# A change to a kernel

A Trainium2 kernel in raw Bass. Each change is traced through the code before it is run; then its result is given, and at the end why.

## The inputs

From the reference program:

~~~python
kernel_name = 'mk_adaln_d1_jaxref_r4_25defa'
_drawn_inputs = setup_inputs
def setup_inputs(seed: int=0):
    np.random.seed(seed)
    _w = jnp.asarray
    def _L0_attn_setup():
        import jax, jax.numpy as jnp
        import numpy as np
        B, S, D = (2, 512, 256)
        H = 16
        HD = D // H
        WINDOW = 128
        SCALE = HD ** (-0.5)
        def _local_mask(seq_len):
            idx = jnp.arange(seq_len)
            band = jnp.abs(idx[:, None] - idx[None, :]) <= WINDOW // 2
            return jnp.where(band, 0.0, -jnp.inf).astype(jnp.float32)
        key = jax.random.key(seed)
        ks = jax.random.split(key, 5)
        x = jax.random.normal(ks[0], (B, S, D), dtype=jnp.float32)
        w_qkv = jax.random.normal(ks[1], (D, 3 * D), dtype=jnp.float32) * D ** (-0.5)
        b_qkv = jax.random.normal(ks[2], (3 * D,), dtype=jnp.float32) * 0.02
        w_out = jax.random.normal(ks[3], (D, D), dtype=jnp.float32) * D ** (-0.5)
        b_out = jax.random.normal(ks[4], (D,), dtype=jnp.float32) * 0.02
        return {'x': x, 'w_qkv': w_qkv, 'b_qkv': b_qkv, 'w_out': w_out, 'b_out': b_out}
    _L0_attn_in = _L0_attn_setup()
    def _L0_ffn_setup():
        import jax, jax.numpy as jnp
        import numpy as np
        B, S, H, I = (2, 512, 256, 128)
        E, K, G, TG = (64, 8, 8, 4)
        SCALE = 2.5
        CAP = 256
        key = jax.random.key(seed)
        ks = jax.random.split(key, 6)
        hidden_states = jax.random.normal(ks[0], (B, S, H), jnp.float32)
        gate_w = jax.random.normal(ks[1], (E, H), jnp.float32) * 0.02
        gate_bias = jax.random.normal(ks[2], (E,), jnp.float32) * 0.02
        w_gate = jax.random.normal(ks[3], (E, H, I), jnp.float32) * (1.0 / np.sqrt(H))
        w_up = jax.random.normal(ks[4], (E, H, I), jnp.float32) * (1.0 / np.sqrt(H))
        w_down = jax.random.normal(ks[5], (E, I, H), jnp.float32) * (1.0 / np.sqrt(I))
        return {'hidden_states': hidden_states, 'gate_w': gate_w, 'gate_bias': gate_bias, 'w_gate': w_gate, 'w_up': w_up, 'w_down': w_down}
    _L0_ffn_in = _L0_ffn_setup()
    _L0_c = _w((lambda *s: np.random.randn(*s).astype(np.float32) * 0.05)(8, 256))
    _L0_wmod = _w((lambda *s: np.random.randn(*s).astype(np.float32) * 0.05)(256, 6 * 256) * 256 ** (-0.5))
    _d = {'L0_attn_x': _L0_attn_in['x'], 'L0_attn_w_qkv': _L0_attn_in['w_qkv'], 'L0_attn_b_qkv': _L0_attn_in['b_qkv'], 'L0_attn_w_out': _L0_attn_in['w_out'], 'L0_attn_b_out': _L0_attn_in['b_out'], 'L0_ffn_gate_w': _L0_ffn_in['gate_w'], 'L0_ffn_gate_bias': _L0_ffn_in['gate_bias'], 'L0_ffn_w_gate': _L0_ffn_in['w_gate'], 'L0_ffn_w_up': _L0_ffn_in['w_up'], 'L0_ffn_w_down': _L0_ffn_in['w_down'], 'L0_c': _L0_c, 'L0_wmod': _L0_wmod}
    _x0 = _d['L0_attn_x']
    _d['L0_attn_x'] = jax.random.normal(jax.random.fold_in(jax.random.key(seed), 1), (8, 512, 256), dtype=_x0.dtype)
    del _x0
    return _d
def setup_inputs(seed=0):
    import zlib
    import numpy as np
    out = dict(_drawn_inputs(seed))
    spreads = {}
    factors = {'L0_attn_b_qkv': 4.962, 'L0_attn_b_out': 5.555}
    for name, (base, spread) in spreads.items():
        noise = np.random.default_rng([zlib.crc32(name.encode()), seed]).standard_normal(out[name].shape)
        drawn = base * np.exp(spread * noise) if base else spread * noise
        out[name] = jnp.asarray(drawn.astype(out[name].dtype))
    for name, factor in factors.items():
        out[name] = (out[name] * factor).astype(out[name].dtype)
    return out
~~~

## The kernel

This version passes the check below. Parts that the changes do not touch are left out, as marked.

~~~python
from contextlib import ExitStack
import concourse.bass as bass
from concourse import mybir
F32 = mybir.dt.float32
BF16 = mybir.dt.bfloat16
F16 = mybir.dt.float16
I32 = mybir.dt.int32
I16 = mybir.dt.int16
U32 = mybir.dt.uint32
ALU = mybir.AluOpType
ACT = mybir.ActivationFunctionType
AX_X = mybir.AxisListType.X
P = 128
B, S, D = 8, 512, 256
H, HD, BAND = 16, 16, 64
E, K, G, TG = 64, 8, 8, 4
CAP, I = 256, 128
N = B * S
T = S // P
C = D // P
U = T + 1
KW = S + 2 * BAND
QUADS, HQ = H // 4, 4
SLOTS = QUADS * U
EG = E // G
SCALE = float(HD) ** -0.5
EPS = 1e-5
ROUTE_SCALE = 2.5
HW = D + E + 4
IDCOL = D + E
SLOTROWS = E * CAP
BEHIND = float(1 << 19)
NEG = -1e30
TAKEN = -3e38
PAIRS = [(0, 0), (0, 1), (1, 0), (1, 1), (0, 2), (2, 0)]
MROW = len(PAIRS) * HD
KROWS = MROW + 2
NPT = 4
TURN = (0, 2, 1, 3)
PER = dict(
    xn=T, mcol=1, stats=T, aggr=T, rstd=4, hTp=C, hT=C, proj=4, part=12, sub=8, vp=3, v=3, Sp=8 * QUADS, smax=2 * 8 * QUADS, m2=2 * QUADS, mTp=QUADS, mT=QUADS, STp=10 * QUADS,
    exp=10 * QUADS, pv=10 * QUADS, oTs=QUADS, oTp=QUADS, rec=QUADS, on=QUADS,
    onTp=C, onT=C, op=2, t1=2, x1=2, xs=1, stats2=T, aggr2=T, rstd2=8, xn2=T, h2=4, h2Tp=C, h2T=C,
    lg=1, ex=1, route=38, pre=T + 1, idc=1, cntp=1, key=2, near=T,
    qk_ld=192, qk_ld1=192, mrow_ld=64, c_ld=32, x1_st=16,
)
AT = dict(
    load_x=(-14,),
    stats=(-15, -11),
    a_rstd=(-10,),
    a_norm=(-8,),
    a_mod=(-9,),
    hT=(-4, -3),
    proj=(-2, 1, 4, 7),
    sub=(-1, 0, 2, 3, 5, 6, 8, 9),
    part=(-2, -1, 0, 1, 2, 3, 4, 5, 6, 7, 8, 9),
    store=(3, 8, 9, 10),
    stack=(8, 13),
    v=(13, 14, 15),
    zero=(3,),
)
BEHIND_IT = dict(
    onT=(2, 3),
    op=(4, 6),
    x1=(4, 6),
    x1_store=(14,),
    xs=(10,),
# ... lines 68 to 157 left out
HALVES = (slice(0, T // 2), slice(T // 2, T))
# ... lines 159 to 164 left out
def build(nc, x, w_qkv, b_qkv, w_out, b_out, gate_w, gate_bias, w_gate, w_up, w_down, c, wmod, out):
    with ExitStack() as ctx:
# ... lines 167 to 181 left out
        def after(eng, name, bt, k, apart=False):
# ... lines 183 to 214 left out
        s_fg = sem("gate_rows_loaded")
# ... lines 216 to 219 left out
        ACCROWS = N + CAP
# ... lines 221 to 227 left out
        parts_d = [dram(f"parts_d{i}", [2, 3, D, S], BF16) for i in range(2)]
        mod_d = dram("mod_d", [B, 5, D])
        slots_d = dram("slots_d", [SLOTROWS, HW])
        acc_d = [dram(f"acc_d{i}", [ACCROWS, D]) for i in range(3)]
# ... lines 232 to 236 left out
        before = sb("before", [P, P], BF16)
# ... lines 238 to 241 left out
        token = sb("token", [P, N // P], I32)
# ... lines 243 to 261 left out
        parts = sb("parts", [P, 4, 3, S], BF16)
        Qs, Ks, Va = [], [], []
        for i in range(2):
            Qs.append(sb(f"Qs{i}", [P, H, S], BF16))
# ... lines 266 to 272 left out
        OTs = sb("OTs", [P, S])
        rec = sb("rec", [P, T, HQ])
        on = sb("on", [P, T, D])
        onT = sb("onT", [P, C, S])
# ... lines 277 to 285 left out
        H2 = [sb(f"H2_{i}", [P, T, HW]) for i in range(2)]
        dest = [sb(f"dest{i}", [P, T, K], U32) for i in range(2)]
        blank = sb("blank", [P, 2, 4, HW])
# ... lines 289 to 293 left out
        sfc = sb("sfc", [P, T * G, EG])
        tmp = sb("tmp", [P, T * G, EG])
        rep = sb("rep", [P, T * G, EG])
        pairs = sb("pairs", [P, 6, T * G, 4])
        gs = sb("gs", [P, 4, T * G])
        cmp1 = sb("cmp1", [P, T, G, G])
        cmp2 = sb("cmp2", [P, T, G, G])
        top8 = sb("top8", [P, T, 8])
        selb = sb("selb", [P, T * E], BF16)
        wsum = sb("wsum", [P, 3, T])
        Spre = sb("Spre", [P, T + 1, E], BF16)
        minus = sb("minus", [P, 2, P], BF16)
        bvw = rep[:, :, :].rearrange("p g e -> p (g e)").rearrange("p (c n) -> p c n", c=C)
        wm = Qs[1][:, 0:2 * B - 4, :].rearrange("p h n -> p (h n)").bitcast(F32).rearrange("p (c n) -> p c n", c=C)
        gw = on[0:E, 0, :]
        cin = xc[0:B, 0, :]
        sil = x1[0:B, 0:3, :]
        gates = onT[0:B, :, :].rearrange("b i (k d) -> b i k d", k=2)
        att.close()
        moe = ExitStack()
        sb = lambda name, shape, dt=F32: sbt(moe, name, shape, dt)
        NW, NX, NY = 36, 12, 6
        WEIGHTS_BEHIND = 19
        sb("beyond_parameters", [P, 7656])
        wgu, wd = [], []
        for i in range(NW):
            wgu.append(sb(f"wgu{i}", [P, 2, C, I]))
            wd.append(sb(f"wd{i}", [P, D]))
        xg = [sb(f"xg{i}", [P, 2, HW]) for i in range(NX)]
        xgT = [sb(f"xgT{i}", [P, C, CAP]) for i in range(2)]
        sg = [sb(f"sg{i}", [P, CAP]) for i in range(2)]
        hm = [sb(f"hm{i}", [P, CAP]) for i in range(2)]
        ys = [sb(f"ys{i}", [P, 2, D]) for i in range(NY)]
        moe.close()
        end = ExitStack()
        sb = lambda name, shape, dt=F32: sbt(end, name, shape, dt)
        fg = sb("fg", [P, B, D])
        sb("beyond_the_start", [P, 7656 - B * D])
        NF = 8
        f2 = [sb(f"f2_{i}", [P, T, D]) for i in range(B)]
        fa = [sb(f"fa{i}", [P, 2, T, D]) for i in range(NF)]
        end.close()
        eng_moe = dict(
            w_ld=[sem(f"weights_loaded{i}") for i in range(NW)],
            x_ld=[sem(f"slots_loaded{i}") for i in range(NX)],
            y_st=[sem(f"rows_added{i}") for i in range(NY)],
            xTp=sem("rows_turned"), xTc=sem("first_features_kept"), xTd=sem("second_features_kept"), gp=sem("gate_up_made"),
            sg=sem("silu_done"),
            hm=sem("hidden_done"), yp=sem("expert_out_made"), yc=sem("expert_out_scaled"),
            f2_ld=sem("third_sums_loaded"),
            f_ld=[sem(f"sums_loaded{i}") for i in range(NF)], fsum=sem("last_sums"),
            f_st=sem("out_stored"),
        )
        mo = eng_moe
        ACC = [e % 3 if e < 54 else e % 2 for e in range(E)]
        NCONST = 29
        NSET = 4
        BLANKS = 32
        BLANK_AT = {0: [0, 0, 1, 1, 2, 2, 3, 4, 5, 14, 15, 16, 17, 18], 1: [0, 1, 2, 3, 4, 5, 6, 7, 8, 13, 14, 15]}
        BLANKS_FIRST = BLANKS - sum(len(v) for v in BLANK_AT.values())
        FILLS = {3: [0, 1], 4: [2, 3], 0: [4, 5], 1: [6, 7], 2: []}
        LATE = dict(onT=(bA, bST[0]), op=(bST[1], bO), h2T=(bA, bST[0]), lg=(bC, bS[0]), cnt=(bT, bS[1]))
        LATE_ROUTE = PER["route"] - 2 * (T // 2)
        empty_rows = slots_d.rearrange("(h p q e) c -> h q p (e c)", h=2, p=P, e=4)
        def blank_rows(eng, n):
            h, q = divmod(n, BLANKS // 2)
            eng.dma_start(empty_rows[h, q], blank[:, h].rearrange("p e c -> p (e c)")).then_inc(s_blank_st, 16)
        FIRST = (bS[0], bS[1], bST[0], bST[1])
        def sub_no(bt, j, k):
            return (4 * (j // 2) + 2 * k + j % 2 if bt.b <= 1 else 2 * j + k) + 1
        def stage(bt, j):
            return bC if bt.b == 1 and j % 2 else bA
        def load_side(eng, bt, half, which):
            heads = slice(half * H // 2, (half + 1) * H // 2)
            rows = slice(half * P, (half + 1) * P)
            stack, lo = ((Qs, 0), (Ks, BAND))[which]
            for n, pair in enumerate(PAIRS):
                src = parts_d[bt.par][which, pair[which], rows, :].rearrange("(h d) s -> d h s", d=HD)
                eng.dma_start(stack[bt.par][n:MROW:len(PAIRS), heads, lo:lo + S], src
                              ).then_inc(sems[("qk_ld", "qk_ld1")[half]], 16)
        def rows_added(eng, e):
            eng.wait_ge(mo["y_st"][e % NY], 32 * (e // NY + 1))
        block = ctx.enter_context(nc.Block())
        def ahead_of(now, nxt, g, u):
            q = g + 1 + (u >= U - 2)
            return (now, q) if q < QUADS else (nxt, q - QUADS)
        def batches(body):
            for b in range(B):
                body(batch(b - 1) if b > 0 else None, batch(b), batch(b + 1) if b < B - 1 else None)
        @block.sync
        def _(sp):
            bc = lambda ap, n: ap.rearrange("(o d) -> o d", o=1).to_broadcast([P, n])
            sp.dma_start(cin, c[:, :]).then_inc(s_cin, 16)
# ... lines 387 to 403 left out
            for i in range(2):
                sp.dma_start(Ks[i][MROW:KROWS, :, :].rearrange("a h (r n) -> a (h r) n", n=P),
                             onesb[0:2, :].unsqueeze(1).to_broadcast([2, H * KW // P, P])).then_inc(s_ones, 16)
            def zero_acc(bt):
                i = slice(bt.b, bt.b + 1)
                if bt.b == 0:
                    sp.dma_start(acc_d[0][N:ACCROWS, :].rearrange("(p r) d -> p (r d)", p=P), zero[:, 0:CAP * D // P]
                                 ).then_inc(s_zero, 16)
                for k in range(1, 3):
                    for h in range(2):
                        dst = acc_d[k].rearrange("r d -> (r d)").rearrange("(b h p n) -> b h p n", b=B, h=2, p=P)[i, h]
# ... lines 415 to 419 left out
            def load_x(bt):
                after(sp, "xn", bt, 0)
                row = x[bass.ds(bt.b, 1)] if not isinstance(bt.b, int) else x[bt.b:bt.b + 1]
                sp.dma_start(xt[:], row.rearrange("o (t p) d -> p (o t) d", p=P)).then_inc(x_ld[bt.par], 16)
            def load_c(bt):
                after(sp, "h2", bt, 0)
                after(sp, "xs", bt, 0)
                i = bass.ds(bt.b, 1) if not isinstance(bt.b, int) else slice(bt.b, bt.b + 1)
                sp.dma_start(xc[:], x[i].rearrange("o (t p) d -> p (o t) d", p=P)).then_inc(sems["c_ld"], 16)
                sp.dma_start(mr[:], mod_d[i, 0:4, :].rearrange("o k d -> o (k d)").to_broadcast([P, 4 * D])
# ... lines 430 to 459 left out
                        store_parts(bt, j)
                    for bt, k in steps("stack", now, slot):
                        after(sp, "exp", now, 2 * slot)
                        load_stack(bt, k)
                    for _ in at("zero", slot):
                        zero_acc(now)
                    for bt, _ in behind("x1_store", now, slot):
                        store_x1(bt)
                    if not nxt and slot >= 1:
                        early_w(now, slot)
            def early_w(now, slot):
                if slot == 1:
                    after(sp, "pv", now, 0)
                    after(sp, "vp", Batch(now.b + 1, 0, 0), 0)
                    for j in range(4):
                        parts_stored(sp, now.b, j)
                after(sp, "exp", now, 2 * slot)
                load_w(slice(slot - 1, slot), slot - 1)
            def store_x1(bt):
                after(sp, "xs", bt, 1)
                sp.dma_start(acc_d[0][bt.b * S:(bt.b + 1) * S, :].rearrange("(t p) d -> p t d", p=P), x1[:]
                             ).then_inc(sems["x1_st"], 16)
            def store_mod():
                sp.wait_ge(s_v0, 10)
                sp.dma_start(mod_d[:, 0:5:4, :], gates[:, 0, :, :]).then_inc(s_mod_st, 16)
                sp.dma_start(mod_d[:, 3, :], sil[:, 2, :]).then_inc(s_mod_st, 16)
                sp.dma_start(mod_d[:, 1:3, :], gates[:, 1, :, :]).then_inc(s_mod_st, 16)
            first = batch(0)
            for j in range(4):
                store_parts(first, j)
                if j == 1:
                    load_stack(first, 0, range(1))
            load_stack(first, 1)
            batches(body)
            last = batch(B - 1)
            load_c(last)
            rows = slots_d.rearrange("(h p e) c -> p h e c", h=2, p=P)
            def load_f2():
                rows_added(sp, max(e for e in range(E) if ACC[e] == 2))
                for b in range(B):
                    sp.dma_start(f2[b][:], acc_d[2][b * S:(b + 1) * S, :].rearrange("(p t) d -> p t d", p=P)
                                 ).then_inc(mo["f2_ld"], 16)
            def load_slots(e):
                if e >= NX:
                    rows_added(sp, e - NX)
                sp.dma_start(xg[e % NX][:], rows[:, :, e, :]).then_inc(mo["x_ld"][e % NX], 16)
            after(sp, "pv", batch(B), 0)
            for n in range(WEIGHTS_BEHIND, NW):
                load_w(slice(n, n + 1), n)
            store_x1(last)
            for i in range(2):
                sp.wait_ge(sent[i], 16 * T * K * B // 2)
            for e in range(NX):
                load_slots(e)
            for e in range(E):
                if NX <= e + 8 < E:
                    load_slots(e + 8)
                if e + NW < E:
                    sp.wait_ge(mo["yp"], e + 1)
                    load_w(slice(e + NW, e + NW + 1), e)
                if e == E - 5:
                    load_f2()
            sp.dma_start(fg[:], mod_d[:, 4, :].unsqueeze(0).to_broadcast([P, B, D])).then_inc(s_fg, 16)
            for e in range(E - NY, E):
                rows_added(sp, e)
            def load_f(i, n):
                for k in range(2):
                    sp.dma_start(fa[n][:, k], acc_d[k][0:N, :].rearrange("(b p t) d -> b p t d", b=B, p=P)[i]
                                 .rearrange("o p t d -> p (o t) d")).then_inc(mo["f_ld"][n], 16)
            def store_f(i, n):
                sp.dma_start(out[i].rearrange("o (p t) d -> p (o t) d", p=P), fa[n][:, 0]).then_inc(mo["f_st"], 16)
            for b in range(B):
                if b >= NF:
                    sp.wait_ge(mo["f_st"], 16 * (b - NF + 1))
                load_f(slice(b, b + 1), b % NF)
                if b >= NF - 1:
                    sp.wait_ge(mo["fsum"], 3 * (b - NF + 2))
                    store_f(slice(b - NF + 1, b - NF + 2), (b + 1) % NF)
            for b in range(B - NF + 1, B):
                sp.wait_ge(mo["fsum"], 3 * (b + 1))
                store_f(slice(b, b + 1), b % NF)
            sp.wait_ge(mo["f_st"], 16 * B)
        @block.gpsimd
        def _(pool):
            gp = nc.gpsimd
            n = [0]
            last_slot = pool.to_reg(SLOTROWS - 1)
            last_acc = pool.to_reg(ACCROWS - 1)
            def const(ins):
                ins.then_inc(s_const, 1)
                n[0] += 1
                pool.wait_ge(s_const, n[0])
            const(gp.memset(half_c[:], -0.5))
            const(gp.memset(ident[:], 0.0))
            const(gp.affine_select(out=ident[:], in_=ident[:], compare_op=ALU.not_equal, fill=1.0, base=0,
                                   pattern=[[-1, P]], channel_multiplier=1))
            const(gp.tensor_copy(identb[:], ident[:]))
            const(gp.tensor_scalar(minus[:, 0, :], ident[:], -1.0 / SCALE, None, ALU.mult))
            const(gp.tensor_scalar(minus[:, 1, :], ident[:], -1.0, None, ALU.mult))
            pool.wait_ge(s_blank, 1)
            gp.iota(blank[:, :, :, IDCOL].bitcast(I32), pattern=[[P, 2], [0, 4]], base=N, channel_multiplier=1).then_inc(s_blank, 1)
            def a_rstd(bt):
                after(pool, "aggr", bt, T)
                after(pool, "xn", bt, 0)
                gp.tensor_scalar(ve[:], mv[:, :, 1], EPS, None, ALU.add).then_inc(sems["rstd"], 1)
                after(pool, "rstd", bt, 1)
                gp.tensor_tensor(rs[:], ve[:], half_c[:], ALU.pow).then_inc(sems["rstd"], 1)
                gp.tensor_scalar(nmean[:], mv[:, :, 0], -1.0, None, ALU.mult).then_inc(sems["rstd"], 1)
                after(pool, "rstd", bt, 3)
                gp.tensor_tensor(nmean[:], nmean[:], rs[:], ALU.mult).then_inc(sems["rstd"], 1)
            def c_rstd(bt, half):
                ts = HALVES[half]
                after(pool, "aggr2", bt, ts.stop)
                after(pool, "xn2", bt, 0)
                gp.tensor_scalar(ve2[:, ts], mv2[:, ts, 1], EPS, None, ALU.add).then_inc(sems["rstd2"], 1)
                after(pool, "rstd2", bt, 4 * half + 1)
                gp.tensor_tensor(rs2[:, ts], ve2[:, ts], half_c[:, ts], ALU.pow).then_inc(sems["rstd2"], 1)
                gp.tensor_scalar(nmean2[:, ts], mv2[:, ts, 0], -1.0, None, ALU.mult).then_inc(sems["rstd2"], 1)
                after(pool, "rstd2", bt, 4 * half + 3)
                gp.tensor_tensor(nmean2[:, ts], nmean2[:, ts], rs2[:, ts], ALU.mult).then_inc(sems["rstd2"], 1)
            def send(bt, i):
# ... lines 581 to 593 left out
                pool.indirect_dma_start(
                    out=slots_d[:, :], in_=H2[bt.par][:, t, :], in_offset=None,
                    out_offset=bass.IndirectOffsetOnAxis(ap=dest[bt.par][:, t, k:k + 1], axis=0),
                    bounds_check=last_slot, oob_is_err=False).then_inc(sent[bt.par], 16)
# ... lines 598 to 622 left out
                                   pattern=[[0, 3], [-1, 2 * P]], channel_multiplier=1))
            const(gp.memset(mask[:, 0, 0:BAND], NEG))
            const(gp.memset(mask[:, 2, 2 * P - BAND:2 * P], NEG))
            const(gp.iota(enum[:], pattern=[[0, T], [1, E]], base=0, channel_multiplier=0,
                          allow_small_or_imprecise_dtypes=True))
            const(gp.memset(lowerg[:], 1.0))
            const(gp.affine_select(out=lowerg[:], in_=lowerg[:], compare_op=ALU.is_gt, fill=0.0, base=0,
                                   pattern=[[1, G], [-1, G]], channel_multiplier=0))
            const(gp.iota(token[:], pattern=[[P, N // P]], base=0, channel_multiplier=1))
            const(gp.memset(zero[:], 0.0))
            for i in range(2):
                const(gp.memset(Va[i][:, :, :, HD:HD + 1], 1.0))
                const(gp.memset(Va[i][:, :, :, HD + 1:], 0.0))
            const(gp.memset(hT[:, :, 0:BAND], 0.0))
            const(gp.memset(hT[:, :, BAND + S:KW], 0.0))
            const(gp.memset(M2[:], 0.0))
            const(gp.memset(Spre[:], 0.0))
            for i in range(2):
                const(gp.memset(H2[i][:, :, IDCOL + 1:HW], 0.0))
            assert n[0] == NCONST
            batches(body)
            last = batch(B - 1)
            pre = batch(B - 2)
            for bt, _ in ((batch(b), 0) for b in range(B - 3, B - 2)):
                for i in range(sum(n for s, n in SENDS_OF[bt.b].items() if s < 2 * SLOTS), T * K):
                    send(bt, i)
            sent_before = sum(SENDS_OF[B - 2].values())
            for i in range(sent_before, sent_before + 8):
                send(pre, i)
            c_rstd(last, 0)
            for i in range(sent_before + 8, sent_before + 10):
                send(pre, i)
            c_rstd(last, 1)
            for i in range(sent_before + 10, T * K):
                send(pre, i)
            for i in range(T * K):
                send(last, i)
            def scatter(e):
                for h in range(2):
                    pool.indirect_dma_start(
                        out=acc_d[ACC[e]][:, :], in_=ys[e % NY][:, h, :], in_offset=None,
                        out_offset=bass.IndirectOffsetOnAxis(ap=xg[e % NX][:, h, IDCOL:IDCOL + 1].bitcast(U32), axis=0),
                        bounds_check=last_acc, oob_is_err=True, compute_op=ALU.add).then_inc(mo["y_st"][e % NY], 16)
            after(pool, "x1_st", Batch(B, 0, 0), 0)
            pool.wait_ge(s_zero, 16 * (4 * B + 1))
            for e in range(E):
                pool.wait_ge(mo["yc"], 2 * e + 2)
                same = [f for f in range(e) if ACC[f] == ACC[e]]
                if same:
                    rows_added(pool, same[-1])
                scatter(e)
        @block.scalar
        def _(act):
            sc_ = nc.scalar
            act.wait_ge(s_cin, 16)
            sc_.activation(sil[:, 0, :], cin, ACT.Exp, scale=-1.0).then_inc(s_a0, 1)
            def a_norm(bt):
                after(act, "rstd", bt, 4)
                after(act, "hTp", bt, 0)
                for t in range(T):
                    sc_.activation(xn[:, t, :], xt[:, t, :], ACT.Identity, scale=rs[:, t:t + 1], bias=nmean[:, t:t + 1]
                                   ).then_inc(sems["xn"], 1)
            def a_hT(bt, k, bank=bA):
                after(act, "hTp", bt, k + 1)
                after(act, "mcol", bt, 1)
                after(act, "vp", bt, 0)
                sc_.activation(hT[:, k, BAND:BAND + S], bank[:, :], ACT.Identity, scale=mcol[:, 2 + k:3 + k],
                               bias=mcol[:, k:k + 1]).then_inc(sems["hT"], 1)
            def a_part(bt, j, k, bank=bA):
                if k == 0:
                    after(act, "proj", bt, j + 1)
                    parts_stored(act, bt.b - 1, j)
                else:
                    after(act, "sub", bt, sub_no(bt, j, k - 1))
                f = TURN[j]
                sc_.activation(parts[:, j, k, :], bank[:, :], ACT.Identity, scale=SCALE if f < 2 else 1.0,
                               bias=bqk[:, f:f + 1]).then_inc(sems["part"], 1)
            def a_v(bt, j):
# ... lines 701 to 703 left out
                us = slice(2 * j, min(2 * j + 2, U))
# ... lines 705 to 820 left out
            def scale_y(e):
                act.wait_ge(mo["yp"], e + 1)
                if e >= NY:
                    rows_added(act, e - NY)
                yb = bO if e % 2 == 0 else bT
                for h in range(2):
                    sc_.activation(ys[e % NY][:, h, :], yb[:, h * D:(h + 1) * D], ACT.Copy,
                                   scale=xg[e % NX][:, h, D + e:D + e + 1]).then_inc(mo["yc"], 1)
# ... lines 829 to 837 left out
        def _(pe):
# ... lines 839 to 877 left out
            def a_proj(bt, j, bank=bA):
# ... lines 879 to 888 left out
                for k in range(C):
                    last = mm(bank[:, :], wqkv[:, k, f * P:(f + 1) * P], hT[:, k, BAND:BAND + S], start=(k == 0), stop=(k == C - 1))
# ... lines 891 to 927 left out
            def scoresT(bt, g, u, p):
# ... lines 929 to 935 left out
                mm(bST[m % 2][:, 0:2 * (hi - lo)].rearrange("p (h q) -> p h q", h=2), identb[:],
                   half.unsqueeze(1).to_broadcast([P, 2, hi - lo]), start=True, stop=False, skip_group_check=True)
# ... lines 938 to 942 left out
            def values(bt, g, u, p):
# ... lines 944 to 948 left out
                rows = slice(BAND, P) if u == 0 else slice(0, BAND) if u == U - 1 else slice(0, P)
# ... lines 950 to 1083 left out
            def turn_half(bank, rows):
                for k in range(C):
                    for i in range(2):
                        at = (2 * k + i) * P
                        turned = nc.tensor.transpose(bank[:, at:at + P], rows(i, slice(k * P, (k + 1) * P)), ident[:])
# ... lines 1089 to 1132 left out
            def turn_x(e):
                par = e % 2
                pe.wait_ge(mo["x_ld"][e % NX], 16 * (e // NX + 1))
# ... lines 1136 to 1139 left out
                for k, bank in ((0, bS[par]), (1, bA if par == 0 else bC)):
                    for h in range(2):
                        last = nc.tensor.transpose(bank[:, h * P:(h + 1) * P], xg[e % NX][:, h, k * P:(k + 1) * P],
# ... lines 1143 to 1172 left out
        def _(dve):
# ... lines 1174 to 1184 left out
            def a_mod(bt):
                after(dve, "hT", bt, 0)
                i = bt.b if isinstance(bt.b, int) else None
                src = modT[:, i, :] if i is not None else modT[:, bass.ds(bt.b, 1), :].rearrange("p o n -> p (o n)")
                v.tensor_copy(mcol[:], src).then_inc(sems["mcol"], 1)
            def maxima(bt, g, ks):
                for n in ks:
# ... lines 1192 to 1196 left out
                    for i in range(2):
# ... lines 1198 to 1200 left out
                        ins = v.tensor_tensor_reduce(out=junk[:, i, :], in0=bS[n % 2][:, i * 2 * P:(i + 1) * 2 * P],
                                                     in1=mask[:, edge, :], scale=1.0, scalar=TAKEN, op0=ALU.add,
                                                     op1=ALU.max, accum_out=mrowmax[:, h, t:t + 1])
                        ins.then_inc(sems["smax"], 1)
            def split_m(bt, g):
# ... lines 1206 to 1208 left out
                v.tensor_scalar(M2[:, 0:16], flat, -1.0, None, ALU.mult).then_inc(sems["m2"], 1)
                after(dve, "m2", bt, 2 * g + 1)
                v.scalar_tensor_tensor(M2[:, 16:32], flat, -1.0, M2[:, 0:16], ALU.mult, ALU.subtract
                                       ).then_inc(sems["m2"], 1)
            def norm_o(bt, g):
# ... lines 1214 to 1220 left out
                v.tensor_tensor(on[:, :, g * 64:(g + 1) * 64].rearrange("p t (h d) -> p t h d", d=HD), src[:, :, :, 0:HD],
                                rec[:, :, :].unsqueeze(3).to_broadcast([P, T, HQ, HD]), ALU.mult).then_inc(sems["on"], 1)
            def c_x1(bt, n, bank=bC):
# ... lines 1224 to 1228 left out
                v.tensor_tensor(dst, bank[:, :].rearrange("p (t d) -> p t d", t=2),
                                mr[:, 0, :].unsqueeze(1).to_broadcast([P, 2, D]), ALU.mult).then_inc(sems["t1"], 1)
                after(dve, "t1", bt, n + 1)
                v.tensor_tensor(dst, dst, xc[:, 2 * n:2 * n + 2, :], ALU.add).then_inc(sems["x1"], 1)
# ... lines 1233 to 1241 left out
            def c_norm(bt, half):
# ... lines 1243 to 1245 left out
                for k in range(2):
                    if k == 1:
                        after(dve, "h2", bt, 2 * half + 1)
                    v.tensor_tensor(rows, rows, mr[:, 2 - k, :].unsqueeze(1).to_broadcast([P, T // 2, D]),
                                    (ALU.mult, ALU.add)[k]).then_inc(sems["h2"], 1)
            def c_xs(bt):
                after(dve, "xn2", bt, T)
                v.tensor_tensor(x1[:], x1[:], mr[:, 3, :].unsqueeze(1).to_broadcast([P, T, D]), ALU.mult
                                ).then_inc(sems["xs"], 1)
            def out_bias(part):
                if part == 0:
                    dve.wait_ge(s_par, 16 * 5)
                    v.tensor_copy(bvw, bvc[:].unsqueeze(2).to_broadcast([P, C, P])).then_inc(s_bo, 1)
                elif part == 1:
                    dve.wait_ge(s_pe0, 7)
                    v.tensor_tensor(bo[:], bo[:], bC[:, 0:D], ALU.add).then_inc(s_bo, 1)
# ... lines 1262 to 1269 left out
                else:
                    v.tensor_scalar(bo3[:, 0, :], selb[:], ident[:, 0:1], None, ALU.mult).then_inc(s_bo, 1)
                    dve.wait_ge(s_bo, 7)
                    v.scalar_tensor_tensor(bo3[:, 0, :], bo3[:, 1, :], ident[:, 1:2], bo3[:, 0, :], ALU.mult, ALU.add
                                           ).then_inc(s_bo, 1)
                    dve.wait_ge(s_bo, 8)
                    v.scalar_tensor_tensor(bo3[:, 0, :], sc[:], ident[:, 2:3], bo3[:, 0, :], ALU.mult, ALU.add
# ... lines 1277 to 1279 left out
            def late_route(bt, h):
                ts = HALVES[h]
                gts = slice(ts.start * G, ts.stop * G)
                es = slice(ts.start * E, ts.stop * E)
# ... lines 1284 to 1294 left out
                other = g4.unsqueeze(2).to_broadcast([P, n, G, G])
                own = g4.unsqueeze(3).to_broadcast([P, n, G, G])
                wide = lambda ap: ap.unsqueeze(2).to_broadcast([P, n * G, EG])
                more, same = cmp1[:, ts], cmp2[:, ts]
                after(dve, "ex", bt, h + 1)
                step(v.tensor_scalar, ex[:, es], ex[:, es], 1.0, None, ALU.add)
                step(v.reciprocal, s, ex[:, es])
                step(v.tensor_tensor, f.rearrange("p (t g) e -> p t (g e)", t=n), per_t(s),
                     gb[:, :].unsqueeze(1).to_broadcast([P, n, E]), ALU.add)
# ... lines 1304 to 1313 left out
                step(v.tensor_tensor, g3, g0, g1, ALU.add)
                step(v.tensor_tensor, more, other, own, ALU.is_gt)
                step(v.tensor_tensor, same, other, own, ALU.is_equal)
                step(v.tensor_tensor, same, same, lowerg[:, :, :].unsqueeze(1).to_broadcast([P, n, G, G]), ALU.mult)
                step(v.tensor_tensor, more, more, same, ALU.add)
                step(v.tensor_reduce, g0, more.rearrange("p t g h -> p (t g) h"), AX_X, ALU.add)
                step(v.tensor_scalar, g1, g0, TG - 0.5, None, ALU.is_lt)
                step(v.tensor_scalar, g2, g1, 1.0, -NEG, ALU.subtract, ALU.mult)
                step(v.tensor_tensor, m, f, wide(g1), ALU.mult)
                step(v.tensor_tensor, m, m, wide(g2), ALU.add)
# ... lines 1324 to 1333 left out
                for t in range(T)[ts]:
                    after(dve, "pre", bt, t + 1)
                    v.tensor_tensor(Spre[:, t + 1, :], Spre[:, t, :], selb[:, t * E:(t + 1) * E], ALU.add
                                    ).then_inc(sems["pre"], 1)
                step(v.tensor_tensor, s, s, selb[:, es], ALU.mult)
                step(v.tensor_reduce, wsum[:, 0, ts], per_t(s), AX_X, ALU.add)
                step(v.tensor_scalar, wsum[:, 1, ts], wsum[:, 0, ts], 1e-20, None, ALU.add)
                step(v.reciprocal, wsum[:, 2, ts], wsum[:, 1, ts])
                step(v.tensor_tensor, per_t(s), per_t(s), wsum[:, 2, ts].unsqueeze(2).to_broadcast([P, n, E]), ALU.mult)
                step(v.tensor_scalar, H2[bt.par][:, ts, D:D + E], per_t(s), ROUTE_SCALE, None, ALU.mult)
                v.tensor_copy(H2[bt.par][:, ts, IDCOL].bitcast(I32), token[:, bt.b * T:(bt.b + 1) * T][:, ts]
                              ).then_inc(sems["idc"], 1)
                assert done[0] == LATE_ROUTE * (h + 1), done[0]
            def late_key(bt, h):
# ... lines 1348 to 1351 left out
                v.scalar_tensor_tensor(key[:, ts, :].rearrange("p t e -> p (t e)"), selb[:, 2 * h * E:2 * (h + 1) * E], BEHIND,
                                       LATE["cnt"][h][:, 0:2 * E], ALU.mult, ALU.subtract).then_inc(sems["key"], 1)
# ... lines 1354 to 1357 left out
                v.tensor_scalar(dest[bt.par][:, ts], near[:, ts], -1.0, BEHIND, ALU.mult, ALU.add).then_inc(sems["key"], 1)
            def c_route(bt, part):
# ... lines 1360 to 1366 left out
                other = g4.unsqueeze(2).to_broadcast([P, T, G, G])
                own = g4.unsqueeze(3).to_broadcast([P, T, G, G])
                wide = lambda n: gs[:, n, :].unsqueeze(2).to_broadcast([P, T * G, EG])
# ... lines 1370 to 1375 left out
                if part == 0:
                    after(dve, "ex", bt, 1)
                    step(v.tensor_scalar, ex[:], ex[:], 1.0, None, ALU.add)
                    step(v.reciprocal, sc[:], ex[:])
                    step(v.tensor_tensor, sfc[:, :, :].rearrange("p (t g) e -> p t (g e)", t=T), per_t(sc[:, :]),
                         gb[:, :].unsqueeze(1).to_broadcast([P, T, E]), ALU.add)
# ... lines 1382 to 1391 left out
                elif part == 3:
                    step(v.tensor_tensor, gs[:, 2, :], lo2[:, :, 0], lo2[:, :, 1], ALU.max)
                    step(v.tensor_tensor, gs[:, 1, :], gs[:, 1, :], gs[:, 2, :], ALU.max)
                    step(v.tensor_tensor, gs[:, 3, :], gs[:, 0, :], gs[:, 1, :], ALU.add)
                elif part == 4:
                    step(v.tensor_tensor, cmp1[:], other, own, ALU.is_gt)
                    step(v.tensor_tensor, cmp2[:], other, own, ALU.is_equal)
                    step(v.tensor_tensor, cmp2[:], cmp2[:], lowerg[:, :, :].unsqueeze(1).to_broadcast([P, T, G, G]),
                         ALU.mult)
                elif part == 5:
                    step(v.tensor_tensor, cmp1[:], cmp1[:], cmp2[:], ALU.add)
                    step(v.tensor_reduce, gs[:, 0, :], cmp1[:, :, :, :].rearrange("p t g h -> p (t g) h"), AX_X, ALU.add)
                    step(v.tensor_scalar, gs[:, 1, :], gs[:, 0, :], TG - 0.5, None, ALU.is_lt)
                elif part == 6:
                    step(v.tensor_scalar, gs[:, 2, :], gs[:, 1, :], 1.0, -NEG, ALU.subtract, ALU.mult)
                    step(v.tensor_tensor, tmp[:], sfc[:], wide(1), ALU.mult)
                    step(v.tensor_tensor, tmp[:], tmp[:], wide(2), ALU.add)
# ... lines 1409 to 1414 left out
                elif part == 9:
# ... lines 1416 to 1419 left out
                    for t in range(T):
                        after(dve, "pre", bt, t + 1)
                        v.tensor_tensor(Spre[:, t + 1, :], Spre[:, t, :], selb[:, t * E:(t + 1) * E], ALU.add
                                        ).then_inc(sems["pre"], 1)
                elif part == 10:
                    step(v.tensor_tensor, sc[:], sc[:], selb[:], ALU.mult)
                    step(v.tensor_reduce, wsum[:, 0, :], per_t(sc[:, :]), AX_X, ALU.add)
                    step(v.tensor_scalar, wsum[:, 1, :], wsum[:, 0, :], 1e-20, None, ALU.add)
                    step(v.reciprocal, wsum[:, 2, :], wsum[:, 1, :])
                else:
                    step(v.tensor_tensor, per_t(sc[:, :]), per_t(sc[:, :]),
                         wsum[:, 2, :].unsqueeze(2).to_broadcast([P, T, E]), ALU.mult)
                    step(v.tensor_scalar, H2[bt.par][:, :, D:D + E], per_t(sc[:, :]), ROUTE_SCALE, None, ALU.mult)
                    v.tensor_copy(H2[bt.par][:, :, IDCOL].bitcast(I32), token[:, bt.b * T:(bt.b + 1) * T]
                                  ).then_inc(sems["idc"], 1)
                assert done[0] == ROUTE_PARTS[part + 1], (part, done[0])
            def e_key(bt):
                after(dve, "cntp", bt, 1)
                need(dve, sent[bt.par], 16 * T * K * (bt.b // 2))
                v.scalar_tensor_tensor(key[:, :, :].rearrange("p t e -> p (t e)"), selb[:], BEHIND, bC[:, 0:T * E],
                                       ALU.mult, ALU.subtract).then_inc(sems["key"], 1)
# ... lines 1441 to 1444 left out
                v.tensor_scalar(dest[bt.par][:], near[:], -1.0, BEHIND, ALU.mult, ALU.add).then_inc(sems["key"], 1)
            gg = gates[:, 0].rearrange("b k d -> b (k d)")
            sgn = sil[:, 0:2, :].rearrange("b k d -> b (k d)")
            def mod_gates(part):
                if part == 0:
                    dve.wait_ge(s_pe0, 6)
                    v.tensor_copy(gates[:, 1, 0, :], bST[1][0:B, 0:D]).then_inc(s_v1, 1)
                    v.tensor_scalar(gates[:, 1, 1, :], bST[1][0:B, D:2 * D], 1.0, None, ALU.add).then_inc(s_v1, 1)
                    v.tensor_copy(gg, bST[0][0:B, :]).then_inc(s_v1, 1)
                elif part == 1:
                    dve.wait_ge(s_v1, 3)
                    v.tensor_scalar(sgn, gg, 0.0, 2.0, ALU.is_ge, ALU.mult).then_inc(s_v1, 1)
                    dve.wait_ge(s_v1, 4)
                    v.scalar_tensor_tensor(gg, gg, -1.0, gg, ALU.mult, ALU.max).then_inc(s_v1, 1)
                    v.tensor_scalar(sgn, sgn, 1.0, None, ALU.subtract).then_inc(s_v1, 1)
                else:
# ... lines 1461 to 1463 left out
                    v.tensor_tensor(gg, gg, sgn, ALU.mult).then_inc(s_v0, 1)
                    dve.wait_ge(s_v0, 9)
                    v.reciprocal(sil[:, 2, :], gates[:, 0, 1, :]).then_inc(s_v0, 1)
            def body(prev, now, nxt):
                for slot in range(SLOTS):
# ... lines 1469 to 1472 left out
                    if not prev and slot in (7, 12):
                        mod_gates((7, 12).index(slot) + 1)
                    if not prev and slot in (2, 17):
                        out_bias((2, 17).index(slot) + 1)
# ... lines 1477 to 1504 left out
            v.tensor_scalar(sil[:, 1, :], sil[:, 0, :], 1.0, None, ALU.add).then_inc(s_v0, 1)
# ... lines 1506 to 1509 left out
            v.tensor_tensor(sil[:, 2, :], cin, sil[:, 0, :], ALU.mult).then_inc(s_v0, 1)
# ... lines 1511 to 1515 left out
            v.tensor_scalar(modT[:, :, 2:4], cols[:, :, 2:4], 1.0, None, ALU.add).then_inc(s_v0, 1)
            dve.wait_ge(s_wq, 32)
            v.tensor_scalar(bqk[:, 0:2], bqk[:, 0:2], SCALE, None, ALU.mult).then_inc(s_v0, 1)
            dve.wait_ge(s_v0, 6)
            a_mod(batch(0))
            for i in range(2):
                setup(v.memset(Ks[i][0:MROW, :, 0:BAND], 0.0))
                setup(v.memset(Ks[i][0:MROW, :, BAND + S:KW], 0.0))
            assert nset[0] == NSET
            dve.wait_ge(s_pe0, 4)
            v.tensor_copy(gwT[:], bC[:, 0:C * E].rearrange("p (c e) -> p c e", c=C)).then_inc(s_v0, 1)
            mod_gates(0)
            out_bias(0)
            maxima(batch(0), 0, list(range(8)))
            split_m(batch(0), 0)
            maxima(batch(0), 1, FILLS[U - 2] + FILLS[U - 1])
            batches(body)
            last = batch(B - 1)
            norm_o(last, QUADS - 1)
            for n in range(2):
                c_x1(last, n, LATE["op"][n])
                c_stats(last, n)
            c_norm(last, 0)
            c_norm(last, 1)
            late_route(last, 0)
            late_key(last, 0)
            late_route(last, 1)
            late_key(last, 1)
            c_xs(last)
            def take_x(e):
                dve.wait_ge(mo["xTp"], 2 * e + 2)
                need(dve, mo["gp"], e - 1)
                bank = bA if e % 2 == 0 else bC
                v.tensor_copy(xgT[e % 2][:, 1, :], bank[:, 0:CAP]).then_inc(mo["xTd"], 1)
            def hidden(e):
                dve.wait_ge(mo["sg"], e + 1)
                need(dve, mo["yp"], e - 1)
                v.tensor_tensor(hm[e % 2][:], bST[e % 2][:, CAP:2 * CAP], sg[e % 2][:], ALU.mult).then_inc(mo["hm"], 1)
            take_x(0)
            for e in range(E):
                if e < E - 1:
                    take_x(e + 1)
                hidden(e)
            dve.wait_ge(s_fg, 16)
            dve.wait_ge(mo["f2_ld"], 16 * B)
            for b in range(B):
                a = fa[b % NF]
                dve.wait_ge(mo["f_ld"][b % NF], 32 * (b // NF + 1))
                v.tensor_tensor(a[:, 0], a[:, 0], a[:, 1], ALU.add).then_inc(mo["fsum"], 1)
                dve.wait_ge(mo["fsum"], 3 * b + 1)
                v.tensor_tensor(a[:, 0], a[:, 0], f2[b][:], ALU.add).then_inc(mo["fsum"], 1)
                dve.wait_ge(mo["fsum"], 3 * b + 2)
                v.tensor_tensor(a[:, 0], a[:, 0], fg[:, b, :].unsqueeze(1).to_broadcast([P, T, D]), ALU.mult
                                ).then_inc(mo["fsum"], 1)
_INS = ["L0_attn_x", "L0_attn_w_qkv", "L0_attn_b_qkv", "L0_attn_w_out", "L0_attn_b_out", "L0_ffn_gate_w",
        "L0_ffn_gate_bias", "L0_ffn_w_gate", "L0_ffn_w_up", "L0_ffn_w_down", "L0_c", "L0_wmod"]
def kernel(**inputs):
    import numpy as np
    import concourse.bacc as bacc
    from concourse.bass_utils import run_bass_kernel_spmd
    nc = bacc.Bacc("TRN2", target_bir_lowering=False, num_devices=1)
    arrays, args = {}, []
    for name in _INS:
        a = np.ascontiguousarray(inputs[name])
        arrays[name + "_dram"] = a
        args.append(nc.dram_tensor(name + "_dram", a.shape, mybir.dt.from_np(a.dtype), kind="ExternalInput").ap())
    out = nc.dram_tensor("out_dram", (B, S, D), F32, kind="ExternalOutput").ap()
    build(nc, *args, out)
    r = run_bass_kernel_spmd(nc, [arrays], core_ids=[0])
    return r.results[0]["out_dram"]
~~~

## The check

Each version is built for the chip and then run in the instruction-level simulator with its race detector on. The run must end, and the outputs must be finite and agree with the reference within bounds. A version can fail by a data race, a semaphore race, a deadlock, NaN or inf, wrong values, a read of memory that it has not written, or a refusal by the build. The simulator fills memory that was never written with NaN and refuses most reads of bytes that still belong to an earlier tile.

## Change 1, to the kernel above

~~~diff
--- before.py
+++ after.py
@@ -329,7 +329,7 @@
         sb = lambda name, shape, dt=F32: sbt(end, name, shape, dt)
         fg = sb("fg", [P, B, D])
         sb("beyond_the_start", [P, 7656 - B * D])
-        NF = 8
+        NF = B
         f2 = [sb(f"f2_{i}", [P, T, D]) for i in range(B)]
         fa = [sb(f"fa{i}", [P, 2, T, D]) for i in range(NF)]
         end.close()
@@ -345,7 +345,10 @@
             f_st=sem("out_stored"),
         )
         mo = eng_moe
-        ACC = [e % 3 if e < 54 else e % 2 for e in range(E)]
+        ALONE = 3
+        TWO = E - 10
+        ACC = [e % 3 if e < TWO else e % 2 if e < E - ALONE else 0 for e in range(E)]
+        LAST_IN = [max(e for e in range(E) if ACC[e] == k) for k in range(3)]
         NCONST = 29
         NSET = 4
         BLANKS = 32
@@ -494,11 +497,12 @@
             last = batch(B - 1)
             load_c(last)
             rows = slots_d.rearrange("(h p e) c -> p h e c", h=2, p=P)
-            def load_f2():
-                rows_added(sp, max(e for e in range(E) if ACC[e] == 2))
-                for b in range(B):
-                    sp.dma_start(f2[b][:], acc_d[2][b * S:(b + 1) * S, :].rearrange("(p t) d -> p t d", p=P)
-                                 ).then_inc(mo["f2_ld"], 16)
+            def load_f2(b):
+                sp.dma_start(f2[b][:], acc_d[2][b * S:(b + 1) * S, :].rearrange("(p t) d -> p t d", p=P)
+                             ).then_inc(mo["f2_ld"], 16)
+            def load_f(b, k):
+                sp.dma_start(fa[b][:, k], acc_d[k][b * S:(b + 1) * S, :].rearrange("(p t) d -> p t d", p=P)
+                             ).then_inc(mo["f_ld"][b], 16)
             def load_slots(e):
                 if e >= NX:
                     rows_added(sp, e - NX)
@@ -517,27 +521,23 @@
                 if e + NW < E:
                     sp.wait_ge(mo["yp"], e + 1)
                     load_w(slice(e + NW, e + NW + 1), e)
-                if e == E - 5:
-                    load_f2()
-            sp.dma_start(fg[:], mod_d[:, 4, :].unsqueeze(0).to_broadcast([P, B, D])).then_inc(s_fg, 16)
-            for e in range(E - NY, E):
-                rows_added(sp, e)
-            def load_f(i, n):
-                for k in range(2):
-                    sp.dma_start(fa[n][:, k], acc_d[k][0:N, :].rearrange("(b p t) d -> b p t d", b=B, p=P)[i]
-                                 .rearrange("o p t d -> p (o t) d")).then_inc(mo["f_ld"][n], 16)
-            def store_f(i, n):
-                sp.dma_start(out[i].rearrange("o (p t) d -> p (o t) d", p=P), fa[n][:, 0]).then_inc(mo["f_st"], 16)
             for b in range(B):
-                if b >= NF:
-                    sp.wait_ge(mo["f_st"], 16 * (b - NF + 1))
-                load_f(slice(b, b + 1), b % NF)
-                if b >= NF - 1:
-                    sp.wait_ge(mo["fsum"], 3 * (b - NF + 2))
-                    store_f(slice(b - NF + 1, b - NF + 2), (b + 1) % NF)
-            for b in range(B - NF + 1, B):
-                sp.wait_ge(mo["fsum"], 3 * (b + 1))
-                store_f(slice(b, b + 1), b % NF)
+                rows_added(sp, min(LAST_IN[2] + b, LAST_IN[1]))
+                if b == 1:
+                    sp.dma_start(fg[:], mod_d[:, 4, :].unsqueeze(0).to_broadcast([P, B, D])).then_inc(s_fg, 16)
+                load_f2(b)
+            rows_added(sp, LAST_IN[1] - 1)
+            rows_added(sp, LAST_IN[1])
+            for b in range(B):
+                if b % 3 == 2:
+                    rows_added(sp, LAST_IN[1] + (b + 1) // 3)
+                load_f(b, 1)
+            rows_added(sp, E - 1)
+            for b in range(B):
+                load_f(b, 0)
+            for b in range(B):
+                sp.wait_ge(mo["fsum"], 3 * B + 2 * (b + 1))
+                sp.dma_start(out[b].rearrange("(p t) d -> p t d", p=P), fa[b][:, 0]).then_inc(mo["f_st"], 16)
             sp.wait_ge(mo["f_st"], 16 * B)
         @block.gpsimd
         def _(pool):
@@ -658,7 +658,14 @@
             for i in range(T * K):
                 send(last, i)
             def scatter(e):
+                begins = ACC[e] > 0 and ACC.index(ACC[e]) == e
                 for h in range(2):
+                    if begins:
+                        pool.indirect_dma_start(
+                            out=acc_d[ACC[e]][:, :], in_=ys[e % NY][:, h, :], in_offset=None,
+                            out_offset=bass.IndirectOffsetOnAxis(ap=xg[e % NX][:, h, IDCOL:IDCOL + 1].bitcast(U32), axis=0),
+                            bounds_check=last_acc, oob_is_err=True).then_inc(mo["y_st"][e % NY], 16)
+                        continue
                     pool.indirect_dma_start(
                         out=acc_d[ACC[e]][:, :], in_=ys[e % NY][:, h, :], in_offset=None,
                         out_offset=bass.IndirectOffsetOnAxis(ap=xg[e % NX][:, h, IDCOL:IDCOL + 1].bitcast(U32), axis=0),
@@ -1558,15 +1565,19 @@
                 hidden(e)
             dve.wait_ge(s_fg, 16)
             dve.wait_ge(mo["f2_ld"], 16 * B)
+            gate = lambda b: fg[:, b, :].unsqueeze(1).to_broadcast([P, T, D])
             for b in range(B):
-                a = fa[b % NF]
-                dve.wait_ge(mo["f_ld"][b % NF], 32 * (b // NF + 1))
-                v.tensor_tensor(a[:, 0], a[:, 0], a[:, 1], ALU.add).then_inc(mo["fsum"], 1)
-                dve.wait_ge(mo["fsum"], 3 * b + 1)
-                v.tensor_tensor(a[:, 0], a[:, 0], f2[b][:], ALU.add).then_inc(mo["fsum"], 1)
-                dve.wait_ge(mo["fsum"], 3 * b + 2)
-                v.tensor_tensor(a[:, 0], a[:, 0], fg[:, b, :].unsqueeze(1).to_broadcast([P, T, D]), ALU.mult
-                                ).then_inc(mo["fsum"], 1)
+                v.tensor_tensor(f2[b][:], f2[b][:], gate(b), ALU.mult).then_inc(mo["fsum"], 1)
+            for b in range(B):
+                dve.wait_ge(mo["f_ld"][b], 16)
+                v.tensor_tensor(fa[b][:, 1], fa[b][:, 1], gate(b), ALU.mult).then_inc(mo["fsum"], 1)
+                dve.wait_ge(mo["fsum"], B + 2 * b + 1)
+                v.tensor_tensor(f2[b][:], f2[b][:], fa[b][:, 1], ALU.add).then_inc(mo["fsum"], 1)
+            for b in range(B):
+                dve.wait_ge(mo["f_ld"][b], 32)
+                v.tensor_tensor(fa[b][:, 0], fa[b][:, 0], gate(b), ALU.mult).then_inc(mo["fsum"], 1)
+                dve.wait_ge(mo["fsum"], 3 * B + 2 * b + 1)
+                v.tensor_tensor(fa[b][:, 0], fa[b][:, 0], f2[b][:], ALU.add).then_inc(mo["fsum"], 1)
 _INS = ["L0_attn_x", "L0_attn_w_qkv", "L0_attn_b_qkv", "L0_attn_w_out", "L0_attn_b_out", "L0_ffn_gate_w",
         "L0_ffn_gate_bias", "L0_ffn_w_gate", "L0_ffn_w_up", "L0_ffn_w_down", "L0_c", "L0_wmod"]
 def kernel(**inputs):
~~~

### Trace

1. Hunks in order.
- `NF = B`: still 8, so `f2`, `fa` and the `f_ld` list keep their sizes.
- `ACC`, `LAST_IN`: which `acc_d[k]` each expert adds into.
- `load_f2(b)`, `load_f(b, k)`: one DMA each, on `f2_ld` and `f_ld[b]`.
- Tail on sync: waits on `y_st`, an earlier `fg` load, f2 loads, `load_f(b, 1)`, `load_f(b, 0)`, stores.
- `scatter`: a plain write for the first expert of sums 1 and 2.
- Vector tail: `f2`, `fa` and `fg` multiplied and added in another order, with new `fsum` counts.

2. `ACC` by hand. TWO = 54 and E - ALONE = 61. Experts 0..53 give e % 3, 54..60 give 0,1,0,1,0,1,0, and 61..63 give 0. So LAST_IN = [63, 59, 53]. The pool waits for `same[-1]` before each scatter, so 53 complete means sum 2 complete, 59 means sum 1, and 63 means sum 0. Expert 62 is waited for by 63. Every reader of a sum comes behind its last writer.

3. `rows_added(sp, e)` waits for `y_st[e % 6] >= 32 * (e // 6 + 1)`. For 53 it is y_st[5] >= 288, for 59 y_st[5] >= 320, for 63 y_st[3] >= 352. Could increments of 59 help to meet 288? `scale_y(59)` waits `rows_added(act, 53)` and the pool waits for `yc` before scattering 59, so they come later. The f2 loop waits for 53, 54, ..., 59, 59, and each value is reached. No cycle arises: the last slot load was issued at e = 55 and the last weight load at e = 27, both before the tail.

4. Plain scatter. `begins` holds for e = 1 and e = 2. Does overwriting lose a sum? Each is the first writer of its sum after the zeroing, behind `s_zero >= 16 * (4 * B + 1)`. Rows must also be unique, since halves 0 and 1 are in flight together. The blank slots carry N + 128h + p, which is distinct for each h and p, and real slots carry tokens that an expert is given at most once. Overwriting zeros with y equals adding to zeros. Expert 4 waits for expert 1's 32, so no accumulate overlaps the plain write. The two halves write disjoint rows. Whether the detector looks at rows or at the whole `acc_d[..][:, :]` is not printed; `send` uses the same plain form on `slots_d`, though part of it is left out.

5. SBUF reuse, in floats from the common base. Weight slot s starts at 7656 + 768s (512 for `wgu`, 256 for `wd`). f2 covers offsets 0..8192 past 7656, slots 0..10, whose last experts are 36..46: finished at 53. `fg` lies in 0..2048, away from the weights, and is still issued behind expert 53.

6. `fa[b][:, 1]` starts at 8192 + 2048b + 1024. For b = 0 it is 9216..10240, slots 12 and 13, experts 48 and 49. For b = 2 it is 13312..14336, slots 17 and 18, experts 53 and 54. For b = 4 it is 17408..18432, slots 22 and 23, experts 58 and 59, behind the wait for 59. For b = 5 it is 19456..20480, slots 25 and 26, experts 61 and 62. The wait there is `rows_added(sp, 61)`. Slot 26 starts at 19968 and its `wgu` ends exactly at 20480, so only expert 62's gate and up weights are overwritten.

7. Is gate/up of 62 finished when the rows of 61 are added? The PE loop (lines 1143 to 1172) is left out. The printed vector loop calls `take_x(e + 1)` before `hidden(e)`, and `xgT`, `sg`, `hm` and `bST` have two copies each, which fits gate/up of e + 1 before the output matmul of e. The Trainium skill's tensor engine page states that matmuls complete in program order, so that order would cover it. This stays an unproved point. b = 6 (21504..22528, slots 28 and 29) and b = 7 hold no later expert. The [:, 0] halves come after 63.

8. `fsum` counts. First loop: 8. Second: 16, so 24 = 3B. Third: 16, so 40. The wait `B + 2b + 1` is 9 for b = 0 and 23 for b = 7, each met by the multiply just issued, and it covers the f2 multiply. The wait `3B + 2b + 1` is 25 to 39, and sync's `3B + 2(b + 1)` is 26 to 40. All increments are from Vector in order. The arithmetic is gate times each of three sums, equal to gate times the total. All operands are fp32 SBUF.

9. `f_ld`. Before, both DMAs of a slot were waited for together with 32. Now `load_f(b, 1)` and `load_f(b, 0)` each add 16 to `f_ld[b]`, and Vector does `dve.wait_ge(mo["f_ld"][b], 16)` and then reads `fa[b][:, 1]`. Can the second DMA's increments help to meet that 16? It could not if its issue were behind completion of the first. Between them sync has only `rows_added(sp, ...)`, which waits for `y_st`; for b = 0 those are 60, 61 and 63.

10. Does `y_st` for 63 depend on the first load? The chain is scatter 63, `yc`, `scale_y`, `yp`, PE, `hidden(63)`. None waits for `f_ld`; Vector's first `f_ld` wait comes after `hidden(63)`. Sync never waits for `f_ld`, and Vector's waits do not hold back sync before its stores. So for every b from 0 to 7, `load_f(b, 0)` may be issued while `load_f(b, 1)` is in flight.

11. Both run from one queue. The skill's DMA page says completion is not FIFO per issuing engine, that the semaphore counts up to 16 engines finishing independently, and that two DMAs in flight on one semaphore let a wait for the first pass early. For b = 7, say 12 engines of the first and 4 of the second have posted: the count is 16, and part of `fa[7][:, 1]` still holds old weight bytes. The multiply then reads it. This is a wait for 16 that different increments can meet, with an unordered read behind it. A usual run may still land the first load early, but no wait secures that.

12. Neighbours: `f2_ld` is waited for only at its total of 128, so no prefix arises. `s_fg` has one DMA. `f_st` is waited for only at 128. The multiply of `fa[b][:, 0]` waits for 32, the full total.

13. Weighing. The firmest fault is the prefix wait `f_ld[b] >= 16` with two unordered DMAs on that semaphore, present for all eight batches on every schedule. The possible ones are slot 26 at b = 5 and the treatment of the plain scatters. The forecast is that the detector reports the semaphore race at the first `f_ld` wait; the remaining doubt is whether it counts the loads of one queue as ordered.

Verdict before the run: it fails with a semaphore race (chance of passing: 24 in 100).

### Result

The version failed with a semaphore race.

~~~text
SemaphoreRace: SP (I-888) increments semaphore 239:sums_loaded0 from 16 to 32 and is not ordered after DVE (I-13236)'s wait for it >= 16, which can be met by SP (I-877) (incremented it to 16) and also by this update: on hardware the wait may pass after either.
~~~

## Trying a fix

Steps 9 to 11 already found this fault. `SP (I-877)` is the load of `fa[0][:, 1]` that brings `sums_loaded0` to 16, `SP (I-888)` is `load_f(0, 0)` that brings it to 32, and `DVE (I-13236)` is `dve.wait_ge(mo["f_ld"][b], 16)`. A repair must order the second load behind the first one's completion.

~~~diff
--- before.py
+++ after.py
@@ -535,4 +535,5 @@
             rows_added(sp, E - 1)
             for b in range(B):
+                sp.wait_ge(mo["f_ld"][b], 16)
                 load_f(b, 0)
             for b in range(B):
~~~

Each `load_f(b, 0)` now follows a sync wait that only `load_f(b, 1)` can meet, so 16 means the first half has landed, for all eight batches. No semaphore, total or tile changes, and the awaited load is already issued, so no deadlock arises. The remaining risks are `fa[5][:, 1]` over expert 62's gate and up weights, whose order rests on left-out PE lines, and how the detector treats the plain scatters. Passing is more likely than not. Chance of passing: 77 in 100.

The patched version passed the check.

The run confirms that `load_f(b, 0)` behind `sp.wait_ge(mo["f_ld"][b], 16)` closes the race for all eight batches. That cures the fault, though the patched version was not run on a chip. The patch gives up the overlap of a batch's two `fa` loads; the early use of `fa[b][:, 1]` stays. The check also reported nothing on `fa[5][:, 1]` or the plain scatters, but neither was tested alone. The sentence before the run that a repair must order the second load behind the first one's completion is too strict: a semaphore of its own for each half would also remove the race, since the second load could then not meet the wait for the first.

## Why change 1 failed

The rule that decides the case comes from the message: a wait that a later, unordered update can also meet is a race. Before the change, Vector waited for 32, the joint total of both loads, before touching either half. The Trainium skill's DMA page gives the reason on a chip (not run): an early pass lets the multiply read old bytes of `fa[b][:, 1]`, giving wrong sums.

The trace in hindsight. Steps 9 to 11 decided it, and they hold. The recount agrees: `ACC` gives last experts 63, 59 and 53, the `y_st` values are 288, 320 and 352, and `fsum` ends at 40.

The failure settles step 13's doubt: for a partial wait on the semaphore they share, the checker does not count the increments of two loads as ordered just because they are on one queue. The patched version keeps the loads over expert 62's slot and the plain scatters, and it passed, so the check found no fault in either. Step 7's order of matmuls still rests on left-out PE lines.

To carry over. When a change splits a pair of DMAs that were waited for by their joint total, so that one half is consumed early, check whether the second DMA's increments are ordered after the wait for the first, or after the first DMA's own increments. If they are ordered after neither, the partial count on the shared semaphore proves nothing.
